# Routing phase: threshold bit search rewritten to hold the candidate in float bits, with 16-bit counts and grouped loop trips

A Trainium2 kernel in raw Bass, reviewed for correctness before it was run.

## The reference

~~~python
import numpy as np
import jax
import jax.numpy as jnp
def _softmax(x, axis=-1):
    return jax.nn.softmax(x, axis=axis)
def _gelu(x):
    return jax.nn.gelu(x, approximate=True)
def _silu(x):
    return jax.nn.silu(x)
def _sigmoid(x):
    return jax.nn.sigmoid(x)
def _layernorm(x, axis=-1, eps=1e-05):
    m = jnp.mean(x, axis=axis, keepdims=True)
    v = jnp.var(x, axis=axis, keepdims=True)
    return (x - m) / jnp.sqrt(v + eps)
def _scatter_add(tgt, idx, src, axis=0):
    return tgt.at[idx].add(src)
def _segment_sum(src, seg, n):
    return jax.ops.segment_sum(src, seg, n)
kernel_name = 'mk_xattn_ffn_d1_seqx_r4_282c24'
def setup_inputs(seed: int=0):
    np.random.seed(seed)
    _w = jnp.asarray
    def _rec_inputs():
        import jax
        import jax.numpy as jnp
        _rk = jax.random.key(seed)
        x = -0.0002928 + 1 * jax.random.normal(jax.random.fold_in(_rk, 1), (32, 256, 256), jnp.float32)
        _lenS = 256 - jax.random.randint(jax.random.fold_in(_rk, 7), (32,), 0, max(1, 256 // 4) + 1, jnp.int32)
        _lenS2 = 120 - jax.random.randint(jax.random.fold_in(_rk, 8), (32,), 0, max(1, 120 // 4) + 1, jnp.int32)
        _ctx_1024P = jax.random.normal(jax.random.fold_in(_rk, 11), (32, 16, 256), jnp.float32)
        _ctx_1024c = jax.random.dirichlet(jax.random.fold_in(_rk, 511), 0.3 * jnp.ones((16,), jnp.float32), (32, 120))
        _ctx_1024t = jnp.einsum('bsk,bkd->bsd', _ctx_1024c, _ctx_1024P)
        _ctx_1024t = _ctx_1024t * jax.lax.rsqrt(jnp.mean(jnp.square(_ctx_1024t)) + 1e-12) * 0.953939
        ctx_1024 = -1.39393e-06 + 0.999914 * (_ctx_1024t + 0.3 * jax.random.normal(jax.random.fold_in(_rk, 611), (32, 120, 256), jnp.float32))
        return (x, ctx_1024)
    x, ctx_1024 = _rec_inputs()
    def _L0_xattn_setup():
        import jax, jax.numpy as jnp
        import numpy as np
        DIM = 256
        HEADS = 16
        HEAD_DIM = DIM // HEADS
        SCALE = HEAD_DIM ** (-0.5)
        def _split_heads(t):
            b, n, _ = t.shape
            return t.reshape(b, n, HEADS, HEAD_DIM).transpose(0, 2, 1, 3)
        key = jax.random.key(seed)
        ks = jax.random.split(key, 7)
        B, N, M = (2, 512, 512)
        x = jax.random.normal(ks[0], (B, N, DIM), dtype=jnp.float32)
        y = jax.random.normal(ks[1], (B, M, DIM), dtype=jnp.float32)
        s = DIM ** (-0.5)
        Wq = jax.random.normal(ks[2], (DIM, DIM), dtype=jnp.float32) * s
        Wk = jax.random.normal(ks[3], (DIM, DIM), dtype=jnp.float32) * s
        Wv = jax.random.normal(ks[4], (DIM, DIM), dtype=jnp.float32) * s
        Wp = jax.random.normal(ks[5], (DIM, DIM), dtype=jnp.float32) * s
        bp = jax.random.normal(ks[6], (DIM,), dtype=jnp.float32) * 0.01
        return {'x': x, 'y': y, 'Wq': Wq, 'Wk': Wk, 'Wv': Wv, 'Wp': Wp, 'bp': bp}
    _L0_xattn_all = _L0_xattn_setup()
    _L0_xattn_in = {k: v for k, v in _L0_xattn_all.items() if k in ('Wq', 'Wk', 'Wv', 'Wp', 'bp')}
    del _L0_xattn_all
    def _L0_ffn_setup():
        import jax, jax.numpy as jnp
        import numpy as np
        import math
        B, L, D = (4, 1024, 256)
        F = 1024
        E = 16
        CAP_FACTOR = 1.0
        EPS = 1e-05
        key = jax.random.key(seed)
        ks = jax.random.split(key, 8)
        std = 0.02
        return {'x': jax.random.normal(ks[0], (B, L, D), dtype=jnp.float32), 'norm_weight': jnp.ones((D,), dtype=jnp.float32), 'router_weight': jax.random.normal(ks[1], (E, D), dtype=jnp.float32) * std, 'router_bias': jnp.zeros((E,), dtype=jnp.float32), 'fc1_weight': jax.random.normal(ks[2], (E, F, D), dtype=jnp.float32) * std, 'fc1_bias': jnp.zeros((E, F), dtype=jnp.float32), 'fc2_weight': jax.random.normal(ks[3], (E, D, F), dtype=jnp.float32) * std, 'fc2_bias': jnp.zeros((E, D), dtype=jnp.float32)}
    _L0_ffn_all = _L0_ffn_setup()
    _L0_ffn_in = {k: v for k, v in _L0_ffn_all.items() if k in ('norm_weight', 'router_weight', 'router_bias', 'fc1_weight', 'fc1_bias', 'fc2_weight', 'fc2_bias')}
    del _L0_ffn_all
    return {'x': x, 'ctx_1024': ctx_1024, 'L0_xattn_Wq': _L0_xattn_in['Wq'], 'L0_xattn_Wk': _L0_xattn_in['Wk'], 'L0_xattn_Wv': _L0_xattn_in['Wv'], 'L0_xattn_Wp': _L0_xattn_in['Wp'], 'L0_xattn_bp': _L0_xattn_in['bp'], 'L0_ffn_norm_weight': _L0_ffn_in['norm_weight'], 'L0_ffn_router_weight': _L0_ffn_in['router_weight'], 'L0_ffn_router_bias': _L0_ffn_in['router_bias'], 'L0_ffn_fc1_weight': _L0_ffn_in['fc1_weight'], 'L0_ffn_fc1_bias': _L0_ffn_in['fc1_bias'], 'L0_ffn_fc2_weight': _L0_ffn_in['fc2_weight'], 'L0_ffn_fc2_bias': _L0_ffn_in['fc2_bias']}
def reference(x, ctx_1024, L0_xattn_Wq, L0_xattn_Wk, L0_xattn_Wv, L0_xattn_Wp, L0_xattn_bp, L0_ffn_norm_weight, L0_ffn_router_weight, L0_ffn_router_bias, L0_ffn_fc1_weight, L0_ffn_fc1_bias, L0_ffn_fc2_weight, L0_ffn_fc2_bias):
    import jax
    import jax.numpy as jnp
    def _L0_xattn_ref(x, y, Wq, Wk, Wv, Wp, bp):
        import jax, jax.numpy as jnp
        import numpy as np
        DIM = 256
        HEADS = 16
        HEAD_DIM = DIM // HEADS
        SCALE = HEAD_DIM ** (-0.5)
        def _split_heads(t):
            b, n, _ = t.shape
            return t.reshape(b, n, HEADS, HEAD_DIM).transpose(0, 2, 1, 3)
        q = _split_heads(x @ Wq)
        k = _split_heads(y @ Wk)
        v = _split_heads(y @ Wv)
        attn = jnp.einsum('bhid,bhjd->bhij', q, k) * SCALE
        attn = jax.nn.softmax(attn, axis=-1)
        out = jnp.einsum('bhij,bhjd->bhid', attn, v)
        b, h, n, d = out.shape
        out = out.transpose(0, 2, 1, 3).reshape(b, n, h * d)
        return out @ Wp + bp
    def _L0_ffn_ref(x, norm_weight, router_weight, router_bias, fc1_weight, fc1_bias, fc2_weight, fc2_bias):
        import jax, jax.numpy as jnp
        import numpy as np
        import math
        B, L, D = (4, 1024, 256)
        F = 1024
        E = 16
        CAP_FACTOR = 1.0
        EPS = 1e-05
        b, l, d = x.shape
        n_tokens = b * l
        n_experts = router_weight.shape[0]
        capacity = max(1, math.ceil(CAP_FACTOR * n_tokens / n_experts))
        top_k = min(capacity, n_tokens)
        xf = x.reshape(n_tokens, d)
        rms = jnp.sqrt(jnp.mean(xf * xf, axis=-1, keepdims=True) + EPS)
        xn = xf / rms * norm_weight
        logits = xn @ router_weight.T + router_bias
        probs = jax.nn.softmax(logits, axis=-1)
        _, idx = jax.lax.top_k(logits.T, top_k)
        xe = xn[idx]
        h = jnp.einsum('ecd,efd->ecf', xe, fc1_weight) + fc1_bias[:, None, :]
        h = jax.nn.gelu(h, approximate=False)
        y = jnp.einsum('ecf,edf->ecd', h, fc2_weight) + fc2_bias[:, None, :]
        gates = jnp.take_along_axis(probs.T, idx, axis=1)
        flat_idx = idx.reshape(-1)
        contrib = (y * gates[:, :, None]).reshape(-1, d)
        output = jnp.zeros((n_tokens, d), dtype=x.dtype).at[flat_idx].add(contrib)
        gate_sums = jnp.zeros((n_tokens, 1), dtype=x.dtype).at[flat_idx].add(gates.reshape(-1, 1))
        assigned = gate_sums > 0
        output = jnp.where(assigned, output / jnp.where(assigned, gate_sums, 1.0), output)
        return output.reshape(b, l, d)
    x = x + _L0_xattn_ref(_layernorm(x, axis=-1), ctx_1024, L0_xattn_Wq, L0_xattn_Wk, L0_xattn_Wv, L0_xattn_Wp, L0_xattn_bp)
    x = x + _L0_ffn_ref(_layernorm(x, axis=-1), L0_ffn_norm_weight, L0_ffn_router_weight, L0_ffn_router_bias, L0_ffn_fc1_weight, L0_ffn_fc1_bias, L0_ffn_fc2_weight, L0_ffn_fc2_bias)
    return x
_drawn_inputs = setup_inputs
def setup_inputs(seed=0):
    import zlib
    import numpy as np
    out = dict(_drawn_inputs(seed))
    spreads = {'L0_ffn_norm_weight': (1.0, 0.2),
     'L0_ffn_router_bias': (0.0, 2.0),
     'L0_ffn_fc1_bias': (0.0, 0.366),
     'L0_ffn_fc2_bias': (0.0, 0.1)}
    factors = {'L0_xattn_bp': 5.57}
    for name, (base, spread) in spreads.items():
        noise = np.random.default_rng([zlib.crc32(name.encode()), seed]).standard_normal(out[name].shape)
        drawn = base * np.exp(spread * noise) if base else spread * noise
        out[name] = jnp.asarray(drawn.astype(out[name].dtype))
    for name, factor in factors.items():
        out[name] = (out[name] * factor).astype(out[name].dtype)
    return out
~~~

## The kernel before

This version passed the check below.

Parts that the change does not touch are left out, as marked.

~~~python
import concourse.bass as bass
from concourse import mybir
from contextlib import ExitStack
FP32 = mybir.dt.float32
FP32R = mybir.dt.float32r
BF16 = mybir.dt.bfloat16
I32 = mybir.dt.int32
U32 = mybir.dt.uint32
ALU = mybir.AluOpType
ACT = mybir.ActivationFunctionType
AX = mybir.AxisListType
P = 128
B, S, D = 32, 256, 256
M = 120
H, DH = 16, 16
KD = D // P
TB = S // P
N = B * S
NT = N // P
E = 16
F = 1024
KF = F // P
CAP = N // E
NC = 8
CT = N // NC
TC = NT // NC
GT = CAP // P
EG = 4
SA, SB = 32, 16
EPS = 1e-5
SCALE = DH ** -0.5
SU = 2
NU = H // SU
NP = H // 4
MU = 4
NQ = TB * H // MU
GMAX = float(CAP) - 0.5
BACK = (2, 2, 5, 3)
def attention_phase(nc, ctx, sem, bank, ident, L, x, ctxT, wq, wk, wv, wp, bp, nw, rw, rb, out, xn_table):
    def sb(name, shape, dt):
        return ctx.enter_context(nc.sbuf_tensor(name, shape, dt))
    def pair(name, shape, dt):
        return [sb(f"{name}{u}", shape, dt) for u in range(2)]
    wq_sb, wk_sb, wv_sb, wp_sb = (sb(n, [P, KD, D], FP32) for n in ("wq_sb", "wk_sb", "wv_sb", "wp_sb"))
    bp_sb = sb("bp_sb", [P, D], FP32)
    nw_sb = sb("nw_sb", [P, KD], FP32)
    rw_sb = sb("rw_sb", [P, KD, E], FP32)
    rb_sb = sb("rb_sb", [P, E], FP32)
    head_rows = sb("head_rows", [P, P // DH], FP32)
    row_pick_f = sb("row_pick_f", [P, H, M], FP32)
    row_pick = sb("row_pick", [P, H, M], FP32R)
    minus_half = sb("minus_half", [P, TB], FP32)
    X = pair("X", [P, TB, D], FP32)
    XB = pair("XB", [P, TB, D], FP32)
    CTX = pair("CTX", [P, KD, M], FP32)
    bn1, mv1, rstd1 = pair("bn1", [P, TB, 6], FP32), pair("mv1", [P, TB, 2], FP32), pair("rstd1", [P, TB], FP32)
    ve1 = pair("ve1", [P, TB], FP32)
    XN = pair("XN", [P, TB, D], FP32)
    XNT = pair("XNT", [P, KD, S], FP32)
    QH, QL = pair("QH", [P, KD, S], FP32R), pair("QL", [P, KD, S], FP32R)
    KH, KL = pair("KH", [P, KD, M], FP32R), pair("KL", [P, KD, M], FP32R)
    KHZ, KLZ = pair("KHZ", [P, H, M], FP32R), pair("KLZ", [P, H, M], FP32R)
    VA = pair("VA", [P, H, 2 * DH], FP32)
    NM = pair("NM", [P, TB, P], FP32)
    NMT = pair("NMT", [P, S], FP32R)
    PT = pair("PT", [P, H, S], FP32)
    PVS = sb("PVS", [P, 2, 2 * S], FP32)
    RS = pair("RS", [P, TB, H], FP32)
    ON = pair("ON", [P, TB, D], FP32)
    OT = pair("OT", [P, KD, S], FP32)
    X1 = pair("X1", [P, TB, D], FP32)
    bn2, mv2, rstd2 = pair("bn2", [P, TB, 6], FP32), pair("mv2", [P, TB, 2], FP32), pair("rstd2", [P, TB], FP32)
    ve2 = pair("ve2", [P, TB], FP32)
    XN2 = pair("XN2", [P, TB, D], FP32)
    XN2T = pair("XN2T", [P, KD, S], FP32)
    smax_bank = bank[0:2]
    score_bank = bank[2:4]
    pv_bank = bank[4:6]
# ... lines 79 to 106 left out
    def wait(eng, s, value):
        if not isinstance(value, int) or value > 0:
            eng.wait_ge(s, value)
    def run(eng, step):
# ... lines 111 to 113 left out
        step(0, 1, nxt2=True, nxt1=True, now=True, fin=True)
        with eng.Fori(1, B // 2 - 1) as i:
            step(i, 0, nxt2=True, nxt1=True, now=True, fin=True)
            step(i, 1, nxt2=True, nxt1=True, now=True, fin=True)
# ... lines 118 to 123 left out
    def _(sp):
# ... lines 125 to 161 left out
        step(0, 1, True, True)
        with sp.Fori(1, B // 2 - 2) as i:
            step(i, 0, True, True)
            step(i, 1, True, True)
# ... lines 166 to 172 left out
    def _(pool):
# ... lines 174 to 180 left out
        pool.wait_ge(pool_const, 8)
        pool.affine_select(out=ident[:, :], in_=ident[:, :], compare_op=ALU.not_equal, fill=1.0, base=0,
                           pattern=[[-1, P]], channel_multiplier=1).then_inc(pool_const, 1)
        pool.affine_select(out=row_pick_f[:, :, :], in_=row_pick_f[:, :, :], compare_op=ALU.not_equal, fill=1.0,
                           base=0, pattern=[[-1, H], [0, M]], channel_multiplier=1).then_inc(pool_const, 1)
        pool.affine_select(out=head_rows[:, :], in_=head_rows[:, :], compare_op=ALU.is_ge, fill=0.0,
                           base=0, pattern=[[-DH, P // DH]], channel_multiplier=1).then_inc(pool_const, 1)
        pool.wait_ge(pool_const, 11)
        pool.affine_select(out=head_rows[:, :], in_=head_rows[:, :], compare_op=ALU.is_ge, fill=0.0,
                           base=DH - 1, pattern=[[DH, P // DH]], channel_multiplier=-1).then_inc(pool_const, 1)
        pool.wait_ge(pool_const, 12)
        def mask_heads(dst, src, ready):
            hc = P // DH
            for g in range(KD):
                ins = pool.tensor_tensor(
                    dst[:, g * hc:(g + 1) * hc, :],
                    src[:, g:g + 1, :].bitcast(FP32).to_broadcast([P, hc, M]),
                    head_rows[:, :].rearrange("p (a o) -> p a o", o=1).to_broadcast([P, hc, M]), ALU.mult)
            ins.then_inc(ready, 1)
        def step(i, c, nxt2, nxt1, now, fin):
# ... lines 201 to 205 left out
            if fin:
                pool.wait_ge(stats2_ready, s)
                pool.sem_inc(pool_passed, 1)
                pool.tensor_scalar(ve2[v][:, :], mv2[v][:, :, 1], 1.0 + EPS, EPS * EPS, ALU.mult, ALU.add) \
                    .then_inc(ve2_ready, 1)
                pool.wait_ge(ve2_ready, s)
                pool.tensor_tensor(rstd2[v][:, :], ve2[v][:, :], minus_half[:, :], ALU.pow).then_inc(rstd2_ready, 1)
            if nxt2:
                pool.wait_ge(stats1_ready, s + 3)
                pool.sem_inc(pool_passed, 1)
                pool.tensor_scalar(ve1[u][:, :], mv1[u][:, :, 1], 1.0, EPS, ALU.mult, ALU.add).then_inc(ve1_ready, 1)
                pool.wait_ge(ve1_ready, s + 3)
                pool.tensor_tensor(rstd1[u][:, :], ve1[u][:, :], minus_half[:, :], ALU.pow).then_inc(rstd1_ready, 1)
            if nxt1:
# ... lines 220 to 223 left out
                pool.tensor_tensor(XB[v][:, :, :], X[v][:, :, :],
                                   bp_sb[:, :].rearrange("p (o d) -> p o d", o=1).to_broadcast([P, TB, D]),
                                   ALU.add).then_inc(xb_ready, 1)
            if nxt2:
                pool.wait_ge(kh_ready, s + 3)
# ... lines 229 to 287 left out
    def _(dve):
        dve.wait_ge(pool_const, 12)
        dve.tensor_copy(row_pick[:, :, :], row_pick_f[:, :, :]).then_inc(const_ready, 1)
        def step(i, c, nxt2, nxt1, now, fin):
# ... lines 292 to 300 left out
            if fin:
# ... lines 302 to 306 left out
                for t in range(TB):
                    ins = dve.tensor_tensor(
                        ON[v][:, t, :].rearrange("p (h e) -> p h e", e=DH), pv[t][:, :, 0:DH],
                        RS[v][:, t, :].rearrange("p (h o) -> p h o", o=1).to_broadcast([P, H, DH]), ALU.mult)
                ins.then_inc(on_ready, 1)
            row_max(0)
            row_max(1)
            row_max(2)
            if fin:
                dve.wait_ge(proj_done, s)
                dve.wait_ge(xb_ready, s)
                if not isinstance(s, int) or s >= 3:
                    dve.wait_ge(x1_stored[v], 16 * (i + (c - 1) // 2))
                dve.tensor_tensor(X1[v][:, :, :], misc_b[:, :].rearrange("p (t d) -> p t d", d=D), XB[v][:, :, :],
                                  ALU.add).then_inc(x1_ready, 1)
                dve.wait_ge(x1_ready, s)
                for t in range(TB):
# ... lines 324 to 340 left out
            if fin:
                dve.wait_ge(rstd2_ready, s)
                if not isinstance(s, int) or s >= 3:
                    dve.wait_ge(xn2_stored[v], 16 * (i + (c - 1) // 2))
                for t in range(TB):
                    ins = dve.tensor_scalar(XN2[v][:, t, :], X1[v][:, t, :], mv2[v][:, t, 0:1], rstd2[v][:, t:t + 1],
                                            ALU.subtract, ALU.mult)
                ins.then_inc(xn2_ready, 1)
            row_max(5)
            if nxt2:
# ... lines 351 to 355 left out
                for t in range(TB):
                    ins = dve.tensor_scalar(XN[u][:, t, :], X[u][:, t, :], mv1[u][:, t, 0:1], rstd1[u][:, t:t + 1],
                                            ALU.subtract, ALU.mult)
                ins.then_inc(xn_ready, 1)
            row_max(6)
            row_max(7)
            if fin:
                dve.wait_ge(logit_done, s)
                dve.tensor_tensor(L[:, bass.ds(TB * (s - 1), TB), :],
                                  misc_a[:, 0:TB * E].rearrange("p (t e) -> p t e", e=E),
                                  rb_sb[:, :].rearrange("p (o e) -> p o e", o=1).to_broadcast([P, TB, E]),
                                  ALU.add).then_inc(logit_ready, 1)
            if nxt2:
                dve.wait_ge(qh_ready, s + 3)
# ... lines 370 to 493 left out
                ins.then_inc(logit_done, 1)
            if nxt2:
                pe.wait_ge(xn_ready, s + 3)
                if fin:
                    pe.wait_ge(xn2T_ready, s)
                elif nxt1:
                    pe.wait_ge(va_ready, s + 2)
                transpose_rows(misc_b, XN[u], xnT_done)
            if nxt1:
                pe.wait_ge(max_ready, NQ * (s + 2))
                if fin:
                    pe.wait_ge(logit_ready, s)
                elif nxt2:
                    pe.wait_ge(kl_ready, s + 3)
                for t in range(TB):
                    ins = pe.transpose(misc_a[:, t * P:(t + 1) * P], NM[v][:, t, :], ident[:, :])
                ins.then_inc(nmT_done, 1)
            if nxt2:
                pe.wait_ge(xnT_ready, s + 3)
                for g in range(KD):
                    for k in range(KD):
                        ins = pe.matmul(misc_b[:, g * S:(g + 1) * S], wq_sb[:, k, g * P:(g + 1) * P], XNT[u][:, k, :],
                                        start=k == 0, stop=k == KD - 1)
                ins.then_inc(q_done, 1)
        run(pe, step)
def routing_phase(nc, ctx, sem, bank, ident, L, idx_in, idx_out, gate_table):
    def sb(name, shape, dt):
        return ctx.enter_context(nc.sbuf_tensor(name, shape, dt))
    LT = sb("LT", [P, CT], FP32)
    LP = sb("LP", [P, TC, NC * E], FP32)
    junk = sb("junk", [P, CT], FP32)
    eq = sb("eq", [P, CT], FP32)
    gt = sb("gt", [P, CT], FP32)
    zero_row = sb("zero_row", [P, CT], FP32)
    prefix = sb("prefix", [P, CT], FP32)
    chosen = sb("chosen", [P, CT], FP32)
    slot = sb("slot", [P, CT], FP32)
    same_e = sb("same_e", [P, P], FP32)
    same_e_below = sb("same_e_below", [P, P], FP32)
    ge_mod = sb("ge_mod", [P, P], FP32)
    prior, cand, mask_x, bit, taken = (sb(n, [P, 1], U32) for n in ("prior", "cand", "mask_x", "bit", "taken"))
    prior_i = sb("prior_i", [P, 1], I32)
    counts = sb("counts", [P, 2], FP32)
    need = sb("need", [P, 8], FP32)
    mx, sm, rsm = (sb(n, [P, NT], FP32) for n in ("mx", "sm", "rsm"))
    probs = sb("probs", [P, NT, E], FP32)
    expl = sb("expl", [P, NT, E], FP32)
    slot_t = sb("slot_t", [P, NT, E], I32)
    slot_a_i, slot_b_i = sb("slot_a_i", [P, NT, E], I32), sb("slot_b_i", [P, NT, E], I32)
    slot_a, slot_b = sb("slot_a", [P, NT, E], BF16), sb("slot_b", [P, NT, E], BF16)
    taken_f = sb("taken_f", [P, NT, E], FP32)
    gates = sb("gates", [P, NT, E], FP32)
    p_col = sb("p_col", [P, 1], FP32)
    t_val = sb("t_val", [P, NT, EG], BF16)
    hot_a = sb("hot_a", [P, SA, NT * EG], BF16)
    hot_b = sb("hot_b", [P, SB, NT * EG], BF16)
    val_b = sb("val_b", [P, 2, SB, NT * EG], BF16)
    pt = [sb(f"pt{g}", [P, 2, SB], FP32) for g in range(E // EG)]
    ids = [sb(f"ids{g}", [P, 2, SB], I32) for g in range(E // EG)]
    logits_t = bank[0:2]
    cnt_bank = bank[2]
    slots_t = bank[3:5]
    idx_bank = bank[5:7]
    consts = sem("consts")
    cvt = sem("cvt")
    lp_ready, lt_done = sem("lp_ready"), sem("lt_done")
    step_dve = sem("step_dve")
    count_ready, total_done = sem("count_ready"), sem("total_done")
    mx_ready, lx_ready, ex_ready = sem("mx_ready"), sem("lx_ready"), sem("ex_ready")
    slot_ready, slotT_done = sem("slot_ready"), sem("slotT_done")
    hot_ready, idx_done, ids_ready = sem("hot_ready"), sem("idx_done"), sem("ids_ready")
    gates_ready = sem("gates_ready")
    gates_stored, ids_moved = sem("gates_stored"), sem("ids_moved")
    block = ctx.enter_context(nc.Block())
    @block.gpsimd
    def _(pool):
        pool.memset(same_e[:, :], 0.0).then_inc(consts, 1)
        pool.memset(zero_row[:, :], 0.0).then_inc(consts, 1)
        pool.iota(p_col[:, :], pattern=[[0, 1]], base=0, channel_multiplier=1,
                  allow_small_or_imprecise_dtypes=True).then_inc(consts, 1)
        pool.iota(t_val[:, :, :], pattern=[[1, NT], [0, EG]], base=0, channel_multiplier=0,
                  allow_small_or_imprecise_dtypes=True).then_inc(consts, 1)
        n = 4
        for k in range(-(NC - 1), NC):
            pool.wait_ge(consts, n)
            pool.affine_select(out=same_e[:, :], in_=same_e[:, :], compare_op=ALU.not_equal, fill=1.0, base=k * E,
                               pattern=[[-1, P]], channel_multiplier=1).then_inc(consts, 1)
            n += 1
        pool.wait_ge(consts, n)
        pool.affine_select(out=same_e_below[:, :], in_=same_e[:, :], compare_op=ALU.is_gt, fill=0.0, base=0,
                           pattern=[[1, P]], channel_multiplier=-1).then_inc(consts, 1)
    n_consts = 4 + 2 * NC - 1 + 1
    @block.scalar
    def _(act):
        act.wait_ge(lx_ready, 1)
        act.activation(expl[:, :, :], expl[:, :, :], ACT.Exp).then_inc(ex_ready, 1)
    @block.vector
    def _(dve):
        n = [0]
        def then(ins):
            n[0] += 1
            ins.then_inc(step_dve, 1)
            dve.wait_ge(step_dve, n[0])
        dve.tensor_copy(LP[:, :, :].rearrange("p j (c e) -> p j c e", e=E),
                        L[:, :, :].rearrange("p (c j) e -> p j c e", j=TC)).then_inc(lp_ready, 1)
        dve.wait_ge(lt_done, 1)
        for j in range(2):
            ins = dve.tensor_copy(LT[:, 512 * j:512 * (j + 1)], logits_t[j][:, :])
        then(ins)
        dve.wait_ge(consts, n_consts)
        dve.tensor_scalar(junk[:, :], LT[:, :], 0.0, None, ALU.is_ge, ALU.add, accum_out=counts[:, 0:1]) \
            .then_inc(count_ready, 1)
        dve.wait_ge(total_done, 1)
        then(dve.tensor_scalar(prior_i[:, :], cnt_bank[:, 0:1], GMAX, None, ALU.is_ge))
        then(dve.tensor_scalar(prior[:, :], prior_i[:, :].bitcast(U32), 31, None, ALU.logical_shift_left))
        then(dve.tensor_scalar(prior_i[:, :], prior[:, :].bitcast(I32), 31, None, ALU.arith_shift_right))
        then(dve.memset(bit[:, :], 1 << 30))
        then(dve.memset(taken[:, :], 0x80000000))
        then(dve.tensor_scalar(cand[:, :], prior_i[:, :].bitcast(U32), 0xFFFFFFFF, None, ALU.bitwise_xor))
        then(dve.tensor_tensor(mask_x[:, :], cand[:, :], taken[:, :], ALU.bitwise_or))
        base = n[0]
        with dve.Fori(0, 31) as i:
            dve.tensor_tensor(cand[:, :], prior[:, :], bit[:, :], ALU.bitwise_or).then_inc(step_dve, 1)
            dve.wait_ge(step_dve, 5 * i + (base + 1))
            dve.tensor_tensor(cand[:, :], cand[:, :], mask_x[:, :], ALU.bitwise_xor).then_inc(step_dve, 1)
            dve.wait_ge(step_dve, 5 * i + (base + 2))
            dve.tensor_scalar(junk[:, :], LT[:, :], cand[:, :].bitcast(FP32), None, ALU.is_ge, ALU.add,
                              accum_out=counts[:, 0:1]).then_inc(count_ready, 1)
            dve.wait_ge(total_done, i + 2)
            dve.tensor_scalar(taken[:, :], cnt_bank[:, 0:1], GMAX, bit[:, :], ALU.is_ge, ALU.mult).then_inc(step_dve, 1)
            dve.wait_ge(step_dve, 5 * i + (base + 3))
            dve.tensor_tensor(prior[:, :], prior[:, :], taken[:, :], ALU.bitwise_or).then_inc(step_dve, 1)
            dve.tensor_scalar(bit[:, :], bit[:, :], 1, None, ALU.logical_shift_right).then_inc(step_dve, 1)
            dve.wait_ge(step_dve, 5 * i + (base + 5))
        n[0] = base + 5 * 31
        then(dve.tensor_tensor(cand[:, :], prior[:, :], mask_x[:, :], ALU.bitwise_xor))
        thr = cand[:, :].bitcast(FP32)
        dve.tensor_scalar(gt[:, :], LT[:, :], thr, None, ALU.is_gt, ALU.add, accum_out=counts[:, 0:1]) \
            .then_inc(step_dve, 1)
        dve.tensor_scalar(eq[:, :], LT[:, :], thr, None, ALU.is_equal, ALU.add, accum_out=counts[:, 1:2]) \
            .then_inc(step_dve, 1)
        n[0] += 2
        dve.wait_ge(step_dve, n[0])
        dve.sem_inc(count_ready, 1)
        dve.wait_ge(total_done, 33)
        then(dve.tensor_copy(need[:, 0:4], cnt_bank[:, 0:4]))
        then(dve.tensor_scalar(need[:, 4:5], need[:, 0:1], -1.0, float(CAP), ALU.mult, ALU.add))
        then(dve.tensor_tensor(need[:, 5:6], need[:, 3:4], need[:, 4:5], ALU.min))
        then(dve.tensor_tensor(need[:, 6:7], need[:, 5:6], need[:, 2:3], ALU.add))
        then(dve.tensor_tensor_scan(prefix[:, :], eq[:, :], zero_row[:, :], need[:, 3:4], ALU.add, ALU.add))
        then(dve.tensor_scalar(junk[:, :], prefix[:, :], need[:, 4:5], None, ALU.is_le))
        then(dve.tensor_tensor(eq[:, :], eq[:, :], junk[:, :], ALU.mult))
        then(dve.tensor_tensor(chosen[:, :], gt[:, :], eq[:, :], ALU.add))
        then(dve.tensor_tensor_scan(prefix[:, :], chosen[:, :], zero_row[:, :], need[:, 6:7], ALU.add, ALU.add))
        then(dve.tensor_tensor(slot[:, :], prefix[:, :], chosen[:, :], ALU.mult))
        dve.tensor_scalar(slot[:, :], slot[:, :], -1.0, None, ALU.add).then_inc(slot_ready, 1)
        then(dve.tensor_reduce(mx[:, :], L[:, :, :], axis=AX.X, op=ALU.max))
        dve.tensor_tensor(expl[:, :, :], L[:, :, :],
                          mx[:, :].rearrange("p (t o) -> p t o", o=1).to_broadcast([P, NT, E]),
                          ALU.subtract).then_inc(lx_ready, 1)
        dve.wait_ge(slotT_done, 1)
        for j in range(TC):
            ins = dve.tensor_copy(slot_t[:, j::TC, :],
                                  slots_t[j // 4][:, P * (j % 4):P * (j % 4 + 1)].rearrange("p (c e) -> p c e", e=E))
        then(ins)
        dve.tensor_scalar(slot_a_i[:, :, :], slot_t[:, :, :], 4, None, ALU.arith_shift_right).then_inc(cvt, 1)
        dve.tensor_scalar(slot_b_i[:, :, :], slot_t[:, :, :], SB - 1, None, ALU.bitwise_and).then_inc(cvt, 1)
        dve.wait_ge(cvt, 2)
        dve.tensor_copy(slot_a[:, :, :], slot_a_i[:, :, :]).then_inc(cvt, 1)
        dve.tensor_copy(slot_b[:, :, :], slot_b_i[:, :, :]).then_inc(cvt, 1)
        dve.tensor_scalar(taken_f[:, :, :], slot_t[:, :, :], 0.0, None, ALU.is_ge).then_inc(cvt, 1)
        dve.wait_ge(cvt, 5)
        dve.wait_ge(ex_ready, 1)
        then(dve.tensor_reduce(sm[:, :], expl[:, :, :], axis=AX.X, op=ALU.add))
        then(dve.reciprocal(rsm[:, :], sm[:, :]))
        def along_e(a):
            return a[:, :].rearrange("p (t o) -> p t o", o=1).to_broadcast([P, NT, E])
        then(dve.tensor_tensor(probs[:, :, :], expl[:, :, :], along_e(rsm), ALU.mult))
        then(dve.tensor_tensor(gates[:, :, :], probs[:, :, :], taken_f[:, :, :], ALU.mult))
        then(dve.tensor_reduce(sm[:, :], gates[:, :, :], axis=AX.X, op=ALU.add))
        then(dve.tensor_scalar(mx[:, :], sm[:, :], 0.0, None, ALU.is_equal))
        then(dve.tensor_tensor(sm[:, :], sm[:, :], mx[:, :], ALU.add))
        then(dve.reciprocal(rsm[:, :], sm[:, :]))
        dve.tensor_tensor(gates[:, :, :], probs[:, :, :], along_e(rsm), ALU.mult).then_inc(gates_ready, 1)
        def hot(g):
            es = slice(EG * g, EG * (g + 1))
            if g:
                dve.wait_ge(idx_done, g)
            for a in range(SA):
                dve.tensor_scalar(hot_a[:, a, :].rearrange("p (t e) -> p t e", e=EG), slot_a[:, :, es], float(a), None,
                                  ALU.is_equal)
            for b in range(SB):
                dve.tensor_scalar(hot_b[:, b, :].rearrange("p (t e) -> p t e", e=EG), slot_b[:, :, es], float(b), None,
                                  ALU.is_equal).then_inc(step_dve, 1)
                dve.tensor_scalar(val_b[:, 0, b, :].rearrange("p (t e) -> p t e", e=EG), slot_b[:, :, es], float(b),
                                  p_col[:, :], ALU.is_equal, ALU.mult)
            n[0] += SB
            dve.wait_ge(step_dve, n[0])
            dve.tensor_tensor(val_b[:, 1, :, :], hot_b[:, :, :],
                              t_val[:, :, :].rearrange("p (o t) e -> p o (t e)", o=1).to_broadcast([P, SB, NT * EG]),
                              ALU.mult).then_inc(hot_ready, 1)
        def finish_ids(g):
            dve.wait_ge(idx_done, g + 1)
            then(dve.tensor_copy(pt[g][:, :, :], idx_bank[g % 2][:, 0:2 * SB].rearrange("p (k b) -> p k b", k=2)))
            dve.tensor_scalar(junk[:, 0:SB], pt[g][:, 0, :], float(NT), None, ALU.mult).then_inc(step_dve, 1)
            dve.tensor_scalar(junk[:, SB:2 * SB], pt[g][:, 1, :], float(P), None, ALU.mult).then_inc(step_dve, 1)
            n[0] += 2
            dve.wait_ge(step_dve, n[0])
            dve.tensor_tensor(ids[g][:, 0, :], junk[:, 0:SB], pt[g][:, 1, :], ALU.add).then_inc(ids_ready, 1)
            dve.tensor_tensor(ids[g][:, 1, :], junk[:, SB:2 * SB], pt[g][:, 0, :], ALU.add).then_inc(ids_ready, 1)
        for g in range(E // EG):
            hot(g)
            finish_ids(g)
    @block.tensor
    def _(pe):
        pe.wait_ge(lp_ready, 1)
        for j in range(TC):
            ins = pe.transpose(logits_t[j // 4][:, P * (j % 4):P * (j % 4 + 1)],
                               LP[:, j, :], ident[:, :])
        ins.then_inc(lt_done, 1)
        pe.wait_ge(consts, n_consts)
        pe.wait_ge(count_ready, 1)
        pe.matmul(cnt_bank[:, 0:1], same_e[:, :], counts[:, 0:1], start=True, stop=True).then_inc(total_done, 1)
        with pe.Fori(0, 31) as i:
            pe.wait_ge(count_ready, i + 2)
            pe.matmul(cnt_bank[:, 0:1], same_e[:, :], counts[:, 0:1], start=True, stop=True).then_inc(total_done, 1)
        pe.wait_ge(count_ready, 33)
        pe.matmul(cnt_bank[:, 0:2], same_e[:, :], counts[:, :], start=True, stop=True)
        pe.matmul(cnt_bank[:, 2:4], same_e_below[:, :], counts[:, :], start=True, stop=True).then_inc(total_done, 1)
        pe.wait_ge(slot_ready, 1)
        for j in range(TC):
            ins = pe.transpose(slots_t[j // 4][:, P * (j % 4):P * (j % 4 + 1)], slot[:, P * j:P * (j + 1)], ident[:, :])
        ins.then_inc(slotT_done, 1)
        for g in range(E // EG):
            pe.wait_ge(hot_ready, g + 1)
            if g >= 2:
                pe.wait_ge(ids_ready, 2 * (g - 1))
            for t in range(NT):
                for e in range(EG):
                    ins = pe.matmul(idx_bank[g % 2][SA * e:SA * (e + 1), 0:2 * SB], hot_a[:, :, EG * t + e],
                                    val_b[:, :, :, EG * t + e], start=t == 0, stop=t == NT - 1)
            ins.then_inc(idx_done, 1)
    @block.sync
    def _(sp):
        for g in range(E // EG):
            sp.wait_ge(ids_ready, 2 * (g + 1))
            for e in range(EG):
                for kind, dst in enumerate((idx_in, idx_out)):
                    sp.dma_start(dst[:, EG * g + e, :], ids[g][SA * e:SA * (e + 1), kind, :]) \
                        .then_inc(ids_moved, 16)
            if g == 0:
                sp.wait_ge(gates_ready, 1)
                sp.dma_start(gate_table.rearrange("(p r) o -> p (r o)", p=P), gates[:, :, :].rearrange("p t e -> p (t e)")) \
                    .then_inc(gates_stored, 16)
        sp.wait_ge(ids_moved, 16 * 2 * E)
        sp.wait_ge(gates_stored, 16)
def expert_phase(nc, ctx, sem, bank, ident, idx_in, idx_out, gate_table, xn_table, w1T, b1, w2T, b2, nw, out):
    def sb(name, shape, dt):
        return ctx.enter_context(nc.sbuf_tensor(name, shape, dt))
    def pair(name, shape, dt):
        return [sb(f"{name}{u}", shape, dt) for u in range(2)]
    W1, W2 = sb("W1", [P, KD, F], FP32), sb("W2", [P, KF, D], FP32)
    W1H, W1L = sb("W1H", [P, KD, F], FP32R), sb("W1L", [P, KD, F], FP32R)
    W2H, W2L = sb("W2H", [P, KF, D], FP32R), sb("W2L", [P, KF, D], FP32R)
    B2 = pair("B2", [P, D], FP32)
    B1 = sb("B1", [P, E * KF], FP32)
    NW = sb("NW", [P, KD], FP32)
    gate_row = sb("gate_row", [P, E, GT], I32)
    e_off = sb("e_off", [P, E, GT], I32)
    gate_row0 = sb("gate_row0", [P, E, GT], I32)
    II, IG, IO = pair("II", [P, GT], I32), pair("IG", [P, GT], I32), pair("IO", [P, GT], I32)
    XG = pair("XG", [P, GT, D], FP32)
    G, GK = pair("G", [P, GT], FP32), pair("GK", [P, GT], FP32)
    XTH, XTL = pair("XTH", [P, KD, CAP], FP32R), pair("XTL", [P, KD, CAP], FP32R)
    HF = [sb(f"HF{n}", [P, CAP], FP32) for n in range(4)]
    HH, HL = pair("HH", [P, KF, CAP], FP32R), pair("HL", [P, KF, CAP], FP32R)
    Y0 = sb("Y0", [P, GT, D], FP32)
    C = pair("C", [P, GT, D], FP32)
# ... lines 772 to 788 left out
    def _(sp):
# ... lines 790 to 810 left out
        load_2(1)
        with sp.Fori(1, E // 2) as i:
            for u in range(2):
                load_1(2 * i + u)
# ... lines 815 to 817 left out
    def _(pool):
        pool.iota(e_off[:, :, :], pattern=[[1, E], [0, GT]], base=0, channel_multiplier=0).then_inc(e_off_ready, 1)
        def gather(i, u, first):
            e = 2 * i + u
# ... lines 822 to 826 left out
            for g in range(GT):
                pool.indirect_dma_start(out=XG[u][:, g, :], out_offset=None, in_=xn_table,
                                        in_offset=bass.IndirectOffsetOnAxis(ap=II[u][:, g:g + 1], axis=0)) \
                    .then_inc(gathered[u], 16)
                pool.indirect_dma_start(out=G[u][:, g:g + 1], out_offset=None, in_=gate_table,
                                        in_offset=bass.IndirectOffsetOnAxis(ap=IG[u][:, g:g + 1], axis=0)) \
                    .then_inc(gathered[u], 16)
        def add_up(i, u, first):
# ... lines 835 to 839 left out
            for g in range(GT):
                pool.indirect_dma_start(out=out, in_=C[u][:, g, :], in_offset=None, compute_op=ALU.add,
                                        out_offset=bass.IndirectOffsetOnAxis(ap=IO[u][:, g:g + 1], axis=0)) \
                    .then_inc(added, 16)
        gather(0, 0, True)
        gather(0, 1, True)
        gather(1, 0, False)
        with pool.Fori(1, E // 2 - 1) as i:
            gather(i, 1, False)
            add_up(i - 1, 0, False)
# ... lines 850 to 858 left out
    def _(dve):
        dve.tensor_scalar(gate_row0[:, :, :], idx_in[:, :, :], float(E), None, ALU.mult).then_inc(gi_a, 1)
        dve.wait_ge(gi_a, 1)
        dve.wait_ge(e_off_ready, 1)
        dve.tensor_tensor(gate_row[:, :, :], gate_row0[:, :, :], e_off[:, :, :], ALU.add).then_inc(gi_ready, 1)
        dve.wait_ge(gi_ready, 1)
        def indices(i, u, first):
# ... lines 866 to 880 left out
        def columns(i, u):
            e = 2 * i + u
            dve.wait_ge(xt_done, e + 1)
            for k in range(KD):
                ins = dve.tensor_scalar(XTH[u][:, k, :], xt_bank[k][:, :], NW[:, k:k + 1], None, ALU.mult)
            ins.then_inc(xth_ready, 1)
            dve.wait_ge(xth_ready, e + 1)
            for k in range(KD):
                ins = dve.scalar_tensor_tensor(XTL[u][:, k, :], xt_bank[k][:, :], NW[:, k:k + 1],
                                               XTH[u][:, k, :].bitcast(FP32), ALU.mult, ALU.subtract)
            ins.then_inc(xt_ready, 1)
        def keep_gates(i, u):
            e = 2 * i + u
            if not isinstance(e, int) or e >= 2:
                dve.wait_ge(c_ready, e - 1)
            dve.wait_ge(gathered[u], 16 * 2 * GT * (i + 1))
# ... lines 897 to 903 left out
        def contributions(i, u, first=False):
            e = 2 * i + u
            if not first:
                dve.wait_ge(added, 16 * GT * (e - 1))
            if not first or u:
                dve.wait_ge(c_ready, e)
            dve.tensor_copy(IO[u][:, :], idx_out[:, bass.ds(e, 1), :].rearrange("p o g -> p (o g)"))
            dve.wait_ge(y_done, e + 1)
            dve.wait_ge(b2_loaded[u], 16 * (i + 1))
            for j in range(2):
                ins = dve.tensor_tensor(Y0[:, 2 * j:2 * j + 2, :], y_bank[j][:, :].rearrange("p (g d) -> p g d", d=D),
                                        B2[u][:, :].rearrange("p (o d) -> p o d", o=1).to_broadcast([P, 2, D]), ALU.add)
            ins.then_inc(y0_ready, 1)
            dve.wait_ge(y0_ready, e + 1)
            for g in range(GT):
                ins = dve.tensor_scalar(C[u][:, g, :], Y0[:, g, :], GK[u][:, g:g + 1], None, ALU.mult)
            ins.then_inc(c_ready, 1)
        def turn(i, u, ahead=True, first=False):
            e = 2 * i + u
            split_1(e)
# ... lines 924 to 942 left out
        hidden(0, 1)
        turn(1, 0, first=True)
        turn(1, 1, first=True)
        with dve.Fori(2, E // 2 - 1) as i:
            turn(i, 0)
            turn(i, 1)
        turn(E // 2 - 1, 0)
        turn(E // 2 - 1, 1, ahead=False)
        contributions(E // 2 - 1, 0)
        split_2(E - 1)
        contributions(E // 2 - 1, 1)
    @block.scalar
    def _(act):
# ... lines 956 to 966 left out
        def hidden(i, u, first):
# ... lines 968 to 971 left out
            for f in range(KF):
                act.wait_ge(h_done, KF * e + (f + 1))
                if not isinstance(e, int) or e > 0 or f >= 4:
                    act.wait_ge(hl_ready, KF * e + (f - 3))
                act.activation(HF[f % 4][:, :], h_bank[f % 4][:, :], ACT.Gelu,
# ... lines 977 to 986 left out
        hidden(0, 1, True)
        with act.Fori(1, E // 2) as i:
            for u in range(2):
                split_1(2 * i + u)
# ... lines 991 to 994 left out
    def _(pe):
# ... lines 996 to 1008 left out
        def up(i, u, first):
# ... lines 1010 to 1012 left out
            for f in range(KF):
                if not first or f >= 4:
                    pe.wait_ge(hf_ready, KF * e + (f - 3))
                for k in range(KD):
# ... lines 1017 to 1037 left out
        down(0, 0, True)
        with pe.Fori(1, E // 2 - 1) as i:
            up(i, 0, False)
            columns(i, 1, False)
# ... lines 1042 to 1051 left out
def program(nc, x, ctxT, wq, wk, wv, wp, bp, nw, rw, rb, w1T, b1, w2T, b2, out):
    xn_table = nc.dram_tensor("xn_table", [N, D], FP32, kind="Internal").ap()
    gate_table = nc.dram_tensor("gate_table", [N * E, 1], FP32, kind="Internal").ap()
    with ExitStack() as ctx:
        def sem(name):
            return ctx.enter_context(nc.semaphore(name))
        bank = [ctx.enter_context(nc.psum_tensor(f"bank{n}", [P, 512], FP32)) for n in range(8)]
        ident = ctx.enter_context(nc.sbuf_tensor("ident", [P, P], FP32))
        L = ctx.enter_context(nc.sbuf_tensor("L", [P, NT, E], FP32))
        idx_in = ctx.enter_context(nc.sbuf_tensor("idx_in", [P, E, GT], I32))
        idx_out = ctx.enter_context(nc.sbuf_tensor("idx_out", [P, E, GT], I32))
        with ExitStack() as phase:
            attention_phase(nc, phase, sem, bank, ident, L, x, ctxT, wq, wk, wv, wp, bp, nw, rw, rb, out, xn_table)
        with ExitStack() as phase:
            routing_phase(nc, phase, sem, bank, ident, L, idx_in, idx_out, gate_table)
        with ExitStack() as phase:
            expert_phase(nc, phase, sem, bank, ident, idx_in, idx_out, gate_table, xn_table, w1T, b1, w2T, b2, nw,
                         out.rearrange("b s d -> (b s) d"))
def kernel(**inputs):
    import numpy as np
    import concourse.bacc as bacc
    from concourse.bass_utils import run_bass_kernel_spmd
    t = np.ascontiguousarray
# ... lines 1075 to 1087 left out
    args = [nc.dram_tensor(f"{name}_dram", a.shape, mybir.dt.from_np(a.dtype), kind="ExternalInput").ap()
            for name, a in laid.items()]
    out = nc.dram_tensor("out_dram", (B, S, D), FP32, kind="ExternalOutput").ap()
# ... lines 1091 to 1094 left out
~~~

## The change

The routing phase finds each expert's 512th largest logit by deciding its float bits one at a time. The change shortens the serial chain of each decision: the candidate is kept directly as float bits, the next bit is prepared in a two-slot buffer while TensorE sums the counts, and one two-operation xor undoes a missed bit and sets the next. Per-partition counts and the same-expert matrix move to fp16, which is exact for these integers and cheaper to multiply. Four decisions go into each loop trip to spread the loop's branch cost.

~~~diff
--- before.py
+++ after.py
@@ -3,8 +3,9 @@
 from contextlib import ExitStack
 FP32 = mybir.dt.float32
 FP32R = mybir.dt.float32r
 BF16 = mybir.dt.bfloat16
+FP16 = mybir.dt.float16
 I32 = mybir.dt.int32
 U32 = mybir.dt.uint32
 ALU = mybir.AluOpType
 ACT = mybir.ActivationFunctionType
@@ -34,9 +35,9 @@
 NP = H // 4
 MU = 4
 NQ = TB * H // MU
 GMAX = float(CAP) - 0.5
-BACK = (2, 2, 5, 3)
+ROUNDS = 4
 def attention_phase(nc, ctx, sem, bank, ident, L, x, ctxT, wq, wk, wv, wp, bp, nw, rw, rb, out, xn_table):
     def sb(name, shape, dt):
         return ctx.enter_context(nc.sbuf_tensor(name, shape, dt))
     def pair(name, shape, dt):
@@ -530,10 +531,13 @@
     slot = sb("slot", [P, CT], FP32)
     same_e = sb("same_e", [P, P], FP32)
     same_e_below = sb("same_e_below", [P, P], FP32)
     ge_mod = sb("ge_mod", [P, P], FP32)
-    prior, cand, mask_x, bit, taken = (sb(n, [P, 1], U32) for n in ("prior", "cand", "mask_x", "bit", "taken"))
-    prior_i = sb("prior_i", [P, 1], I32)
+    cand, missed = (sb(n, [P, 1], U32) for n in ("cand", "missed"))
+    bit = [sb(f"bit{u}", [P, 1], U32) for u in range(2)]
+    missed_i, cand_i = (sb(n, [P, 1], I32) for n in ("missed_i", "cand_i"))
+    count16 = sb("count16", [P, 1], FP16)
+    same_e16 = sb("same_e16", [P, P], FP16)
     counts = sb("counts", [P, 2], FP32)
     need = sb("need", [P, 8], FP32)
     mx, sm, rsm = (sb(n, [P, NT], FP32) for n in ("mx", "sm", "rsm"))
     probs = sb("probs", [P, NT, E], FP32)
@@ -556,9 +560,9 @@
     idx_bank = bank[5:7]
     consts = sem("consts")
     cvt = sem("cvt")
     lp_ready, lt_done = sem("lp_ready"), sem("lt_done")
-    step_dve = sem("step_dve")
+    step_dve, bit_ready = sem("step_dve"), sem("bit_ready")
     count_ready, total_done = sem("count_ready"), sem("total_done")
     mx_ready, lx_ready, ex_ready = sem("mx_ready"), sem("lx_ready"), sem("ex_ready")
     slot_ready, slotT_done = sem("slot_ready"), sem("slotT_done")
     hot_ready, idx_done, ids_ready = sem("hot_ready"), sem("idx_done"), sem("ids_ready")
@@ -581,9 +585,10 @@
             n += 1
         pool.wait_ge(consts, n)
         pool.affine_select(out=same_e_below[:, :], in_=same_e[:, :], compare_op=ALU.is_gt, fill=0.0, base=0,
                            pattern=[[1, P]], channel_multiplier=-1).then_inc(consts, 1)
-    n_consts = 4 + 2 * NC - 1 + 1
+        pool.tensor_copy(same_e16[:, :], same_e[:, :]).then_inc(consts, 1)
+    n_consts = 4 + 2 * NC - 1 + 2
     @block.scalar
     def _(act):
         act.wait_ge(lx_ready, 1)
         act.activation(expl[:, :, :], expl[:, :, :], ACT.Exp).then_inc(ex_ready, 1)
@@ -600,34 +605,37 @@
         for j in range(2):
             ins = dve.tensor_copy(LT[:, 512 * j:512 * (j + 1)], logits_t[j][:, :])
         then(ins)
         dve.wait_ge(consts, n_consts)
-        dve.tensor_scalar(junk[:, :], LT[:, :], 0.0, None, ALU.is_ge, ALU.add, accum_out=counts[:, 0:1]) \
+        dve.tensor_scalar(junk[:, :], LT[:, :], 0.0, None, ALU.is_ge, ALU.add, accum_out=count16[:, :]) \
             .then_inc(count_ready, 1)
+        dve.memset(bit[0][:, :], 1 << 30).then_inc(bit_ready, 1)
         dve.wait_ge(total_done, 1)
-        then(dve.tensor_scalar(prior_i[:, :], cnt_bank[:, 0:1], GMAX, None, ALU.is_ge))
-        then(dve.tensor_scalar(prior[:, :], prior_i[:, :].bitcast(U32), 31, None, ALU.logical_shift_left))
-        then(dve.tensor_scalar(prior_i[:, :], prior[:, :].bitcast(I32), 31, None, ALU.arith_shift_right))
-        then(dve.memset(bit[:, :], 1 << 30))
-        then(dve.memset(taken[:, :], 0x80000000))
-        then(dve.tensor_scalar(cand[:, :], prior_i[:, :].bitcast(U32), 0xFFFFFFFF, None, ALU.bitwise_xor))
-        then(dve.tensor_tensor(mask_x[:, :], cand[:, :], taken[:, :], ALU.bitwise_or))
+        then(dve.tensor_scalar(missed_i[:, :], cnt_bank[:, 0:1], GMAX, None, ALU.is_lt))
+        then(dve.tensor_scalar(cand_i[:, :], missed_i[:, :], 31, 31, ALU.logical_shift_left, ALU.arith_shift_right))
+        dve.wait_ge(bit_ready, 1)
+        then(dve.tensor_scalar(cand[:, :], cand_i[:, :].bitcast(U32), bit[0][:, :], None, ALU.bitwise_xor))
         base = n[0]
-        with dve.Fori(0, 31) as i:
-            dve.tensor_tensor(cand[:, :], prior[:, :], bit[:, :], ALU.bitwise_or).then_inc(step_dve, 1)
-            dve.wait_ge(step_dve, 5 * i + (base + 1))
-            dve.tensor_tensor(cand[:, :], cand[:, :], mask_x[:, :], ALU.bitwise_xor).then_inc(step_dve, 1)
-            dve.wait_ge(step_dve, 5 * i + (base + 2))
+        def decide(turn, r):
+            m = 2 * ROUNDS * turn + (base + 2 * r)
             dve.tensor_scalar(junk[:, :], LT[:, :], cand[:, :].bitcast(FP32), None, ALU.is_ge, ALU.add,
-                              accum_out=counts[:, 0:1]).then_inc(count_ready, 1)
-            dve.wait_ge(total_done, i + 2)
-            dve.tensor_scalar(taken[:, :], cnt_bank[:, 0:1], GMAX, bit[:, :], ALU.is_ge, ALU.mult).then_inc(step_dve, 1)
-            dve.wait_ge(step_dve, 5 * i + (base + 3))
-            dve.tensor_tensor(prior[:, :], prior[:, :], taken[:, :], ALU.bitwise_or).then_inc(step_dve, 1)
-            dve.tensor_scalar(bit[:, :], bit[:, :], 1, None, ALU.logical_shift_right).then_inc(step_dve, 1)
-            dve.wait_ge(step_dve, 5 * i + (base + 5))
-        n[0] = base + 5 * 31
-        then(dve.tensor_tensor(cand[:, :], prior[:, :], mask_x[:, :], ALU.bitwise_xor))
+                              accum_out=count16[:, :]).then_inc(count_ready, 1)
+            dve.tensor_scalar(bit[(r + 1) % 2][:, :], bit[r % 2][:, :], 1, None, ALU.logical_shift_right) \
+                .then_inc(bit_ready, 1)
+            dve.wait_ge(total_done, ROUNDS * turn + (r + 2))
+            dve.tensor_scalar(missed[:, :], cnt_bank[:, 0:1], GMAX, bit[r % 2][:, :], ALU.is_lt, ALU.mult) \
+                .then_inc(step_dve, 1)
+            dve.wait_ge(bit_ready, ROUNDS * turn + (r + 2))
+            dve.wait_ge(step_dve, m + 1)
+            dve.tensor_scalar(cand[:, :], cand[:, :], missed[:, :], bit[(r + 1) % 2][:, :],
+                              ALU.bitwise_xor, ALU.bitwise_xor).then_inc(step_dve, 1)
+            dve.wait_ge(step_dve, m + 2)
+        for r in range(31 % ROUNDS):
+            decide(0, r)
+        with dve.Fori(0, 31 // ROUNDS) as turn:
+            for r in range(31 % ROUNDS, 31 % ROUNDS + ROUNDS):
+                decide(turn, r)
+        n[0] = base + 2 * 31
         thr = cand[:, :].bitcast(FP32)
         dve.tensor_scalar(gt[:, :], LT[:, :], thr, None, ALU.is_gt, ALU.add, accum_out=counts[:, 0:1]) \
             .then_inc(step_dve, 1)
         dve.tensor_scalar(eq[:, :], LT[:, :], thr, None, ALU.is_equal, ALU.add, accum_out=counts[:, 1:2]) \
@@ -711,13 +719,16 @@
             ins = pe.transpose(logits_t[j // 4][:, P * (j % 4):P * (j % 4 + 1)],
                                LP[:, j, :], ident[:, :])
         ins.then_inc(lt_done, 1)
         pe.wait_ge(consts, n_consts)
-        pe.wait_ge(count_ready, 1)
-        pe.matmul(cnt_bank[:, 0:1], same_e[:, :], counts[:, 0:1], start=True, stop=True).then_inc(total_done, 1)
-        with pe.Fori(0, 31) as i:
-            pe.wait_ge(count_ready, i + 2)
-            pe.matmul(cnt_bank[:, 0:1], same_e[:, :], counts[:, 0:1], start=True, stop=True).then_inc(total_done, 1)
+        def total(turn, r):
+            pe.wait_ge(count_ready, ROUNDS * turn + (r + 1))
+            pe.matmul(cnt_bank[:, 0:1], same_e16[:, :], count16[:, :], start=True, stop=True).then_inc(total_done, 1)
+        for r in range(32 % ROUNDS or ROUNDS):
+            total(0, r)
+        with pe.Fori(1, 32 // ROUNDS) as turn:
+            for r in range(ROUNDS):
+                total(turn, r)
         pe.wait_ge(count_ready, 33)
         pe.matmul(cnt_bank[:, 0:2], same_e[:, :], counts[:, :], start=True, stop=True)
         pe.matmul(cnt_bank[:, 2:4], same_e_below[:, :], counts[:, :], start=True, stop=True).then_inc(total_done, 1)
         pe.wait_ge(slot_ready, 1)
~~~

## The check

The check is the build for the chip, then a run in the instruction-level simulator with its race detector on. The run must end, and the outputs must be finite and agree with the reference within bounds. The ways it can end:

A. it passes
B. a data race: two accesses to the same memory (SBUF, PSUM or DRAM) that nothing orders, a PSUM bank conflict among them
C. a semaphore race: a wait that different increments can meet, or an increment or clear that is not ordered with a wait and can change what the wait sees
D. deadlock or hang: instructions wait on each other for ever, whether the build finds the cycle, the simulator stops, or the run times out
E. NaN or inf turns up in an output or on the way
F. wrong values: finite, but they differ from the reference by more than the check allows
G. a read of memory that was never written or still holds another tile's data, or an access out of bounds
H. the build refuses the kernel: no space, an operand or instruction that the hardware rules do not allow, or a check of the builder such as low-precision accumulation
I. the chip stops the program with an error

## The review, before the run

**Algorithm.** The old candidate was `(prior | bit) ^ mask_x`.
- For a non-negative threshold this is `1<<30` at the start; for a negative one it is `~(1<<30)`.
- The new `cand_i` is 0 or all ones, and `cand_i ^ bit[0]` gives the same two values.
- Each decision xors out the current bit when the total is below 511.5 and xors in the next. `is_lt` is the complement of the former `is_ge`.
- After bit 0 the shifted bit is 0, so the last `cand` equals the old `prior ^ mask_x`. No extra step is needed.

**Trips.** 31 % 4 = 3, so `decide(0, 0..2)` runs first. Then `Fori(0, 7)` runs r = 3..6, which gives k = 4*turn + r = 3..30. That is 31 decisions, with parity r % 2 = k % 2. On PE, `32 % ROUNDS or ROUNDS` is 4, then turns 1..7 give four each: 32 matmuls.

**Semaphores.**
- `count_ready`: the initial count makes 1, decision k makes k+2, and `sem_inc` makes 33. PE waits for 1..32 and then 33.
- `total_done`: decision k waits for k+2, and the final wait is 33. All match.
- `step_dve`: base is 4 (LT copy, `missed_i`, `cand_i`, `cand`). Decision k waits for base+2k+1 and base+2k+2. `n[0] = base + 2 * 31` agrees.
- `bit_ready`: the memset gives 1 and decision k gives k+2, which is what it waits for.
- `consts`: 4 + 15 + 2 = 21. The earlier `pool.wait_ge(consts, n)` at 19 orders every `same_e` write before `pool.tensor_copy(same_e16...)`, and PE waits for 21.

**Buffers.**
- `bit[(k+1)%2]` is overwritten in decision k. Its readers were the earlier `cand` xor, already waited for, and the shift and `missed` of decision k-1, closed by that decision's `bit_ready` and `step_dve` waits.
- `missed` is rewritten after `dve.wait_ge(step_dve, m + 2)` closed its reader.
- `cand` is rewritten after `total_done`, which follows the completion of the count that read it.
- `count16` is rewritten only after the matmul that read it has incremented `total_done`.
- `cnt_bank` is read by `missed`; the next matmul needs a count issued after that read was waited for. No PSUM conflict.
- `counts` is now first written by the `gt`/`eq` pass, which writes both columns before PE reads them.

**Numerics.** A partition counts at most CT = 1024 elements, and fp16 holds every integer to 2048. The matrix is 0/1. PSUM sums eight such counts in fp32, at most 8192, so totals are exact. `missed` is zero or a power of two, so its fp32 product is exact. Negative thresholds do occur: the router bias has spread 2, while the 94th percentile adds roughly 0.5. The all-ones path is therefore exercised.

**Operand rules.** A U32 pointer scalar was already accepted for `bit` with `ALU.mult`. The xor with two pointer scalars uses one shared dtype. The Trainium skill's page on DVE scalar operands says bitwise mode passes 4-byte pointer scalars as raw bits and that two pointer scalars must share a dtype. The fused shift, `logical_shift_left, ALU.arith_shift_right` on I32, should make 1 into -1 on a 32-bit lane. If the intermediate were treated as unsigned, negative experts would go wrong. All operands start at partition 0.

**Space and names.** The added tensors are a few hundred bytes per partition, and one semaphore is added. No removed routing variable is used later in the visible phase. `BACK` has no visible use.

**Least trusted place.** `accum_out=count16[:, :]` asks an additive accumulation to land in fp16, where every earlier accumulator was fp32. The value is exact, but a builder check on low-precision accumulation could refuse it regardless of range, and no visible line opts out. The documented type restriction on accumulator reads concerns int32, not fp16. The two pointer-scalar xor operations come second.

A 0.66, B 0.03, C 0.02, D 0.02, E 0.01, F 0.07, G 0.01, H 0.17, I 0.01

Forecast: A

## The result

The version passed the check.

## Which parts matter

Each of these was run through the same check:

- the change without its part at lines 585 to 585 (from `n_consts = 4 + 2 * NC - 1 + 1`) of the kernel before: read memory that it had not written, or went out of bounds ("RuntimeError: Attempt to read data for sbuf tensor same_e16 (id: 100) accessed memory that's potentially conflicting with /   - XN1 (line 42, ")

## Why

**`same_e16` before its first reader.** GpSimd's last constant step is `pool.tensor_copy(same_e16[:, :], same_e[:, :]).then_inc(consts, 1)`. The first increments bring `consts` to 4, the fifteen diagonal selects to 19, `same_e_below` to 20 and this copy to 21. The copy's own input is safe, because `pool.wait_ge(consts, n)` with n = 19 stands before it and all writes to `same_e` are then done.

The only reader of `same_e16` is the matmul in `total`, on TensorE. What orders it after the copy is `pe.wait_ge(consts, n_consts)`, backed by DVE's wait for the same total before the first count that PE waits for, and both work only because the line became `n_consts = 4 + 2 * NC - 1 + 2`, which is 21.

The run without that part leaves the line as it was and leaves out the copy too. Both waits are then for 20, which `same_e_below` satisfies, and nothing has written `same_e16`. The simulator stopped on a read of `same_e16` whose bytes potentially conflict with `XN1`, a tensor of the attention phase. The two phases reuse the same SBUF space, so the matmul could have taken stale attention data as its matrix.

**Trip arithmetic.** DVE makes decisions 0..2 outside its loop and 3..30 in seven trips of four, 31 in all. PE makes four totals outside and 28 inside, 32 in all. The two sides group differently, yet decision k waits for `total_done` at k+2, and PE's total number k+1 (counting from 0) waits for `count_ready` at k+2 and brings `total_done` there. DVE's `sem_inc` makes `count_ready` 33, and the last PE increment makes `total_done` 33. A loop start of 0 on PE with the four peeled totals kept would repeat waits already met and issue extra matmuls. This was not run.

**Two-slot `bit`.** Decision k reads `bit[k % 2]` and writes the other slot before `missed` has used the current one. With a single tile the mask would be multiplied by the shifted bit and undo the wrong position (not run). Slot reuse is closed by decision k-1: its `bit_ready` wait covers the shift, and its `step_dve` waits cover `missed`; the earlier `cand` xor that read the slot, one decision before, was waited for there.

**`count16` and `cnt_bank`.** The next count is issued only after `dve.wait_ge(step_dve, m + 2)`. By then the matmul has consumed `count16` (`total_done`) and `missed` has read the bank. PE cannot write the bank again until that next count increments `count_ready`.

**Numbers.** A partition counts over CT = 1024 columns, and fp16 represents every integer up to 2048. The matrix holds 0 and 1, and the PSUM page of the Trainium skill gives matmul output on trn2 as fp32, so totals up to 8192 are exact. The final pass over `gt` and `eq` still uses the fp32 `counts` and `same_e`.

**Bits.** `cand_i` is 0 or all ones, and the xor chain keeps the same candidate as the old `(prior | bit) ^ mask_x`. After the last bit the shifted value is 0, so `cand` is already the threshold.

**Not settled.** Only the `n_consts` part was removed on its own. The pass shows that the builder accepts the fp16 `accum_out` and the two-pointer xor, and that the values are within bounds. It does not show how much of the fp16 range the counts used, nor how many experts took the negative path.

## On a chip

The pass leaves open whether silicon writes the fp16 accumulator and runs the fused `logical_shift_left`, `arith_shift_right` pair as simulated; no chip result for these is shown. For the xor there is partial support: the skill's page on DVE scalar operands reports 4-byte pointer scalars reaching the lane as raw bits on trn2, though it does not name this two-pointer form.

## The review in hindsight

The forecast was right. The step nearest to the one further run is "`consts`: 4 + 15 + 2 = 21", which counts the copy into `same_e16` that the run left out. That copy is what separates the passing version from the one that read `same_e16` with nothing written to it.

The check of each semaphore at decision k, done separately for the DVE and PE loops with their different peeling, supports the low numbers for the hang and semaphore-race letters; the data-race letter rests on the buffer check as well. The old and new candidate formulas were compared for both signs, which closed most of the wrong-value letter.

The largest doubt, 0.17 on a refusal by the build, chiefly over `accum_out=count16[:, :]`, was not borne out: the build accepted it. The review noted that the documented type restriction on accumulator reads concerns int32, not fp16. One claim was firmer than the evidence: "The all-ones path is therefore exercised" rests on an estimate of the router bias and logit spread, not on the drawn values.

## What to carry to other kernels

When a constant is added at the end of one engine's setup, recount the total its readers on other engines wait for. Check also that the producer's own input is covered by a wait. When counts move to a narrower float, bound the largest count against the integers that format holds exactly.
